# A change to a kernel

A Trainium2 kernel in raw Bass. Each change is traced through the code before it is run; then its result is given, and at the end why.

## The inputs

From the reference program:

~~~python
kernel_name = 'mk_conv_attn_hybrid_d4_conv_nchw512_r4_a5e32b'
~~~

The reference program's inputs, by name, type and shape:

~~~text
x: float32 [4, 128, 16, 16]
L0_conv_norm_gamma: float32 [128]
L0_conv_norm_beta: float32 [128]
L0_conv_wq: float32 [128, 128]
L0_conv_bq: float32 [128]
L0_conv_wk: float32 [128, 128]
L0_conv_bk: float32 [128]
L0_conv_wv: float32 [128, 128]
L0_conv_bv: float32 [128]
L0_conv_wp: float32 [128, 128]
L0_conv_bp: float32 [128]
L1_conv_squeeze_w: float32 [16, 128]
L1_conv_squeeze_b: float32 [16]
L1_conv_expand1x1_w: float32 [64, 16]
L1_conv_expand1x1_b: float32 [64]
L1_conv_expand3x3_w: float32 [64, 16, 3, 3]
L1_conv_expand3x3_b: float32 [64]
L2_attn_Wq: float32 [128, 128]
L2_attn_Wk: float32 [128, 128]
L2_attn_Wv: float32 [128, 128]
L2_attn_Wo: float32 [128, 128]
L2_ffn_weight: float32 [128, 128]
L2_ffn_bias: float32 [128]
L3_attn_W_K: float32 [8, 16, 128]
L3_attn_W_Q: float32 [8, 16, 128]
L3_attn_W_V: float32 [8, 16, 128]
L3_attn_W_O: float32 [128, 128]
L3_ffn_W_router: float32 [128, 8]
L3_ffn_W1: float32 [8, 128, 512]
L3_ffn_b1: float32 [8, 512]
L3_ffn_W2: float32 [8, 512, 128]
L3_ffn_b2: float32 [8, 128]
~~~

## The kernel

This version passes the check below. Parts that the changes do not touch are left out, as marked.

~~~python
from contextlib import ExitStack
import concourse.bass as bass
from concourse import mybir
ALU = mybir.AluOpType
ACT = mybir.ActivationFunctionType
AX = mybir.AxisListType
F32 = mybir.dt.float32
BF16 = mybir.dt.bfloat16
F32R = mybir.dt.float32r
U32 = mybir.dt.uint32
C = 128
B, HH, WW = 4, 16, 16
LANES = 2
T = HH * WW
TT = T // 128
NT = B * TT
HEADS, HD = 8, 16
HP = 32
HG = 4
SQ = 16
BAND_FROM = 64
PW = WW + 2
E, HID = 8, 512
HC = HID // 128
UNITS = 6
TOK = B * T
BLOCKS = 2 * E
RING = 4
PIECES = 4
NEG = -1e30
LARGEST = 3e38
ROUND = 1.5 * 2.0 ** 23
WIDTHS = dict(
# ... lines 34 to 38 left out
AT = {}
# ... lines 40 to 43 left out
PACKED = _at
FIRST = AT["wq"]
EARLY = AT["aq"]
GAMMA, BETA, BQ, BK, BV, BP, BSQ, BCONV = range(8)
def build(nc, x, packed, w1, w2, routes, out):
    with ExitStack() as ctx:
        attention_memory = ExitStack()
        def sb(name, shape, dt=F32, scope=ctx):
            return scope.enter_context(nc.sbuf_tensor(name, shape, dt))
        def each(name, shape, dt=F32, n=B, scope=ctx):
            return [sb(f"{name}{i}", shape, dt, scope) for i in range(n)]
        def sem(name):
            return ctx.enter_context(nc.semaphore(name))
        def sems(name, n=B):
            return [sem(f"{name}{i}") for i in range(n)]
        bank = [ctx.enter_context(nc.psum_tensor(f"bank{i}", [128, 512], F32)) for i in range(8)]
        two = [bank[4 * (n % 2) + 2 * (n // 2):][:2] for n in range(B)]
        lane = [bank[4 * (n % 2):][:4] for n in range(B)]
        h_bank = [lane[0][0], lane[0][1], lane[1][0], lane[1][1]]
        y_bank = [lane[0][3], lane[1][3]]
        r_bank = [h_bank[HC - 1], lane[0][2]]
        pk = sb("pk", [128, PACKED])
        def const(name, lo=0, hi=None):
            return pk[:, AT[name] + lo:AT[name] + (WIDTHS[name] if hi is None else hi)]
        def vec(i):
            return pk[:, AT["vecs"] + i:AT["vecs"] + i + 1]
        ident = const("ident")
        neghalf = sb("neghalf", [128, B])
        idle_work = sb("idle_work", [128, 512], BF16)
        bq_scaled = sb("bq_scaled", [128, 1])
        w_fold = sb("w_fold", [128, 128])
        b_fold = sb("b_fold", [128, 1])
        w_sum = sb("w_sum", [128, 2])
        w_mean = sb("w_mean", [128, 2])
        w_less = sb("w_less", [128, 128])
        w_eff = sb("w_eff", [128, 128])
        cmv = sb("cmv", [128, B, 2])
        csq = sb("csq", [128, B])
# ... lines 82 to 114 left out
        conv_memory = ExitStack()
        xs = each("xs", [128, T], scope=conv_memory)
        hn = each("hn", [128, T], scope=conv_memory)
        v0 = each("v0", [128, T], scope=conv_memory)
        x1 = each("x1", [128, T], scope=conv_memory)
        spad = each("spad", [96, HH + 2, PW], scope=conv_memory)
        conv_out = each("conv_out", [128, T], scope=conv_memory)
        conv_memory.close()
        w_hi += [sb(f"w_hi{e}", [128, 2, HID], F32R) for e in range(E // 2, E)]
        w_lo += [sb(f"w_lo{e}", [128, 2, HID], F32R) for e in range(E // 2, E)]
        prob = each("prob", [128, 2, 512], scope=attention_memory)
        probT = each("probT", [128, 2, 512], scope=attention_memory)
        early_prob = each("early_prob", [128, 512], n=2, scope=attention_memory)
        first_memory = ExitStack()
        q = each("q", [128, T], scope=first_memory)
        k = each("k", [128, T], scope=first_memory)
        first_memory.close()
        kM = each("kM", [128, HEADS, T], F32R, n=2, scope=attention_memory)
        rb = each("rb", [128, TT, HEADS, HD], n=2, scope=attention_memory)
        rT = each("rT", [128, T], n=2, scope=attention_memory)
        attnT = each("attnT", [128, TT, 128], n=2, scope=attention_memory)
        q_hi = each("q_hi", [128, 2, T], F32R, n=2, scope=attention_memory)
        q_lo = each("q_lo", [128, 2, T], F32R, n=2, scope=attention_memory)
        k_parts = each("k_parts", [128, 2, T], F32R, n=2, scope=attention_memory)
        attention_memory.close()
        hb = each("hb", [128, HC, 512], n=2)
        hhi = each("hhi", [128, HC, 512], F32R, n=2)
        hlo = each("hlo", [128, HC, 512], F32R, n=2)
        sb("outputs_of_attention", [128, 3 * 1024])
        yc = each("yc", [128, 512], n=2)
        comb_b = each("comb_b", [128, 512], n=RING)
        combT = sb("combT", [E, TOK])
        group_in = sem("group_in")
        consts_in, consts2_in, out_stored = (sem(n) for n in ("consts_in", "consts2_in", "out_stored"))
        x_in = sems("x_in")
        idle_work_ready = sem("idle_work_ready")
        w_in = sems("w_in", 2)
        dve_step, pool_pre, act_pre = sem("dve_step"), sem("pool_pre"), sem("act_pre")
# ... lines 153 to 173 left out
        s_full, max_ready, exp_done, pT_full, pT_ready = (
            sems(n) for n in ("s_full", "max_ready", "exp_done", "pT_full", "pT_ready"))
# ... lines 176 to 179 left out
        gap_ready, exp_gap, comb_ready, combT_full, combT_ready, routes_stored = (
            sem(n) for n in ("gap_ready", "exp_gap", "comb_ready", "combT_full", "combT_ready", "routes_stored"))
# ... lines 182 to 186 left out
        A_WQ, A_WK, A_WV, A_WO = ([const(f"{layer}{n}") for layer in "ac"] for n in "qkvo")
        A_MASK = [[const("band0"), const("band1")], [const("causal1", 128, 256), const("causal1")]]
        IS_LOW, SIGNED_SCALE = const("halves", 0, 1), const("halves", 1, 2)
        PAIRS = ((0, 1), (2, 3))
        LANE_NORMS = ((0, 0), (0, 1), (1, 0), (2, 0), (1, 1), (2, 1), (3, 0), (3, 1))
        LAST_NORM, LAST_ROUTES = 2, 6
        LAST_PARTS = (slice(0, 384), slice(384, 512))
        def normed(j, n):
            return LANE_NORMS.index((j, n // LANES)) + 1
        def passed(a, n):
            return a * (B // LANES) + n // LANES
        def earlier(a, n):
            return (a, n - LANES) if n >= LANES else (a - 1, n + LANES)
        def later(a, n):
            return (a, n + LANES) if n < LANES else (a + 1, n - LANES)
        def norm_bank(j, n):
            return (two[n][0], lane[n][2], lane[n][0], lane[n][2])[j]
        def logits_at(n):
            return lane[n][2][:, 0:TT * E]
        def other(n):
            return (n + 2) % B
        SCORE_BANKS = ((1, range(0, 2)), (0, range(0, 4)), (1, range(2, 4)),
                       (0, range(4, 8)), (1, range(4, 6)), (1, range(6, 8)))
        SECOND_HALF = next(u for u, (_, heads) in enumerate(SCORE_BANKS) if heads[0] >= HG)
        def unit_query(u):
            return SCORE_BANKS[u][0]
        def unit_heads(n, u):
            query, heads = SCORE_BANKS[u]
            return [h ^ (2 * (n % 2)) for h in heads] if query == 1 else list(heads)
        def prob_of(n, u):
            if unit_query(u) == 0:
                return early_prob[n % 2]
            return prob[n][:, sum(unit_query(v) for v in range(u)) % 2, :]
        def unit_keys(a, u):
            return slice(BAND_FROM if (a, unit_query(u)) == (0, 1) else 0, unit_width(u))
        def unit_width(u):
            return (unit_query(u) + 1) * 128
        def row(h):
            return HP * (h % HG) + HD * (h // HG)
        def opening_unit(n, r):
            return next(u for u in range(UNITS) if r in [h % HG for h in unit_heads(n, u)])
        def value_rows(n, kt, h):
            g, r = divmod(h, HG)
            return vh[n][:, kt, g * HG * HP + r * HP:g * HG * HP + (r + 1) * HP]
        def tiles(ap):
            return ap.rearrange("q (i c) -> q i c", i=TT)
        block = ctx.enter_context(nc.Block())
        @block.sync
        def _(sp):
# ... lines 236 to 239 left out
            def load_weights(e):
                raw = w_raw[e % 2]
                sp.dma_start(raw[:, 0, :], w1[e]).then_inc(w_in[e % 2], 16)
                sp.dma_start(raw[:, 1, :].rearrange("p (j c) -> p j c", j=HC),
                             w2[e].rearrange("(j p) c -> p j c", p=128)).then_inc(w_in[e % 2], 16)
            def load_gates(blk):
                h, e = divmod(blk, E)
                sp.dma_start(comb_b[blk % RING][:, :],
                             routes[e:e + 1, h * 512:(h + 1) * 512].to_broadcast([128, 512])
                             ).then_inc(comb_in[blk % RING], 16)
            def load_next_weights(e):
                sp.wait_ge(w_ready, PIECES * (e - 1))
                load_weights(e)
            def place_keys(a, n):
                l = n % 2
                sp.wait_ge(kM_zeroed[l], 1)
                sp.wait_ge(k_parts_ready[l], passed(a, n) + 1)
                for h in range(HG, HEADS):
                    rows = slice(HP * (h % HG), HP * (h % HG) + HP)
                    sp.dma_start(kM[l][rows, h, :].bitcast(F32), k_parts[l][rows, h // HG, :].bitcast(F32)
                                 ).then_inc(kM2_ready[l], 16)
# ... lines 261 to 292 left out
        def _(pool):
            G = nc.gpsimd
# ... lines 295 to 301 left out
            def zero_keys(l):
                if l == 0:
                    pool.wait_ge(s0_full, B)
                G.memset(kM[l][:, HG:HEADS, :].bitcast(F32), 0.0).then_inc(kM_zeroed[l], 1)
            zero_keys(1)
            def power(j, n):
                pool.wait_ge(ln_ve[n % 2], normed(j, n))
                G.tensor_tensor(rstd[n][:, :], mv[n][:, :, 1], neghalf[:, 0:TT], ALU.pow).then_inc(ln_rstd[n % 2], 1)
            def after_norm(j, n):
                pool.wait_ge(ln_h[n % 2], normed(j, n))
            def add_quantized(n):
                l, done = n % 2, n // 2
                pool.wait_ge(quantized[l], done + 1)
                y, z = fy[l], fz[l]
                G.tensor_tensor(z[:, :, :], z[:, :, :], y[:, :, :], ALU.subtract).then_inc(ffn_step[l], 1)
                pool.wait_ge(ffn_step[l], 2 * done + 1)
                G.tensor_tensor(z[:, :, :], z[:, :, :], y[:, :, :], ALU.add).then_inc(ffn_step[l], 1)
                pool.wait_ge(ffn_step[l], 2 * done + 2)
                G.tensor_tensor(t[n][:, :, :], t[n][:, :, :], z[:, :, :], ALU.add).then_inc(x3_ready[l], 1)
            def lower_tokens(n):
                cols = slice(n * T, (n + 1) * T)
                pool.wait_ge(lnT_ready[n % 2], normed(3, n))
                G.tensor_tensor(xlo[:, cols], hT[n][:, :], xhi[:, cols].bitcast(F32), ALU.subtract
                                ).then_inc(xlo_ready, 1)
            def masked_keys(a, n):
                pool.wait_ge(k_parts_ready[n % 2], passed(a, n) + 1)
                for h in unit_heads(n, 2):
                    last = G.tensor_scalar(kM[n % 2][:, h, :], k_parts[n % 2][:, 0, :].bitcast(F32),
                                           const("headmask", h, h + 1), 1.0, ALU.mult, ALU.mult)
                last.then_inc(kM_more_ready[n % 2], 1)
            for j in range(2):
                if j == 1:
                    zero_keys(0)
                for p, ns in enumerate(PAIRS):
                    pool.wait_ge(ve_ready, 2 * j + p + 1)
                    of = slice(ns[0], ns[-1] + 1)
                    G.tensor_tensor(grstd[:, of], gve[:, of], neghalf[:, of], ALU.pow).then_inc(rstd_ready, 1)
            def zero_unseen(n):
                pool.wait_ge(pT0_full, n + 1)
                G.memset(prob[n][:, 0:2, :].rearrange("q b (h k) -> q (b h) k", k=T)[:, :, 0:BAND_FROM], 0.0
                         ).then_inc(unseen_zeroed[n], 1)
            def split_weights(e, i):
                if i == 0:
                    pool.wait_ge(w_in[e % 2], 32 * (e // 2 + 1))
                if i == 0 and e >= E // 2:
                    pool.wait_ge(tok_full, B)
                layer, cols = i // 2, slice(i % 2 * 256, i % 2 * 256 + 256)
                G.tensor_copy(w_hi[e][:, layer, cols], w_raw[e % 2][:, layer, cols]).then_inc(w_upper, 1)
                pool.wait_ge(w_upper, e * PIECES + i + 1)
                G.tensor_tensor(w_lo[e][:, layer, cols], w_raw[e % 2][:, layer, cols],
                                w_hi[e][:, layer, cols].bitcast(F32), ALU.subtract).then_inc(w_ready, 1)
                pool.wait_ge(w_ready, e * PIECES + i + 1)
# ... lines 354 to 447 left out
        def _(act):
            act.dma_start(pk[:, 0:FIRST], packed[:, 0:FIRST]).then_inc(group_in, 16)
            act.dma_start(xs[B - 1][:, :], x[B - 1]).then_inc(x_in[B - 1], 16)
            act.wait_ge(group_in, 16)
            nc.scalar.activation(bq_scaled[:, :], vec(BQ), ACT.Copy, scale=float(C) ** -0.5).then_inc(act_pre, 1)
            act.wait_ge(act_pre, 1)
            act.wait_ge(pool_pre, 1 + 2 * B)
            def copy(dst, src, scale=1.0):
                return nc.scalar.activation(dst, src, ACT.Copy, scale=scale)
            def turned(j, n):
                act.wait_ge(lnT_full[n % 2], normed(j, n))
                if j == 3:
                    copy(xhi[:, n * T:(n + 1) * T], norm_bank(j, n)[:, 0:T])
                if j == 3:
                    copy(acc[:, n * T:(n + 1) * T], norm_bank(j, n)[:, T:2 * T])
                copy(hT[n][:, :], norm_bank(j, n)[:, 0:T]).then_inc(lnT_ready[n % 2], 1)
            def upper_keys(a, n):
                act.wait_ge(ak_full[n % 2], passed(a, n) + 1)
                copy(k_parts[n % 2][:, :, :], lane[n][1][:, :].rearrange("r (g t) -> r g t", g=2)
                     ).then_inc(k_hi_ready[n % 2], 1)
            def upper_queries(a, n):
                act.wait_ge(aq_full[n % 2], passed(a, n) + 1)
                if passed(a, n):
                    b, m = earlier(a, n)
                    act.wait_ge(s_full[m], (b + 1) * UNITS)
                copy(q_hi[n % 2][:, :, :], lane[n][0][:, :].rearrange("r (g t) -> r g t", g=2), SIGNED_SCALE
                     ).then_inc(q_hi_ready[n % 2], 1)
            def masked_keys(a, n):
                act.wait_ge(k_parts_ready[n % 2], passed(a, n) + 1)
                for h in unit_heads(n, 0):
                    last = copy(kM[n % 2][:, h, :], k_parts[n % 2][:, 0, :].bitcast(F32),
                                const("headmask", h, h + 1))
                last.then_inc(kM_ready[n % 2], 1)
            def exps(a, n, u):
                act.wait_ge(max_ready[n], a * UNITS + u + 1)
                if u >= 2:
                    act.wait_ge(pT_full[n], a * UNITS + u - 1)
                if a == 0 and u < 3 and unit_query(u) == 1:
                    act.wait_ge(unseen_zeroed[n], 1)
                width, keys = unit_width(u), unit_keys(a, u)
                for i, h in enumerate(unit_heads(n, u)):
                    of = slice(i * width + keys.start, i * width + keys.stop)
                    last = nc.scalar.activation(
                        prob_of(n, u)[:, of], lane[n][u % 2][:, of], ACT.Exp,
                        bias=negmax[n][:, unit_query(u), h:h + 1], scale=-1.0, accum_out=sums[n][:, unit_query(u), row(h) // HD:row(h) // HD + 1])
                last.then_inc(exp_done[n], 1)
            def probs_turned(a, n, u):
                act.wait_ge(pT_full[n], a * UNITS + u + 1)
                if u >= 2:
                    act.wait_ge(mixed[n % 2], passed(a, n) * UNITS + u - 1)
                copy(probT[n][:, u % 2, :], lane[n][2][:, :]).then_inc(pT_ready[n], 1)
            def exp_of_gap(h):
                act.wait_ge(gap_ready, h + 1)
                of = slice(h * NT // 2, (h + 1) * NT // 2)
                nc.scalar.activation(gap[:, of], gap[:, of], ACT.Exp).then_inc(exp_gap, 1)
            def turn_routes(h):
                act.wait_ge(combT_full, h + 1)
                copy(combT[:, h * 512:(h + 1) * 512], r_bank[h][0:E, :]).then_inc(combT_ready, 1)
# ... lines 506 to 517 left out
            def inverse_sums_turned(a, n):
                act.wait_ge(rT_full[n % 2], passed(a, n) + 1)
                copy(rT[n % 2][:, :], lane[n][2][:, 0:T]).then_inc(rT_ready[n % 2], 1)
            def first_queries(n):
                act.wait_ge(qk_full, n + 1)
                nc.scalar.activation(q[n][:, :], two[n][0][:, 0:T], ACT.Identity, bias=bq_scaled[:, :],
                                     scale=float(C) ** -0.5).then_inc(qk_ready, 1)
            def first_keys(n):
                act.wait_ge(qk_full, n + 1)
                nc.scalar.activation(k[n][:, :], two[n][0][:, T:2 * T], ACT.Identity, bias=vec(BK)
                                     ).then_inc(qk_ready, 1)
            def first_exps(n):
                act.wait_ge(max0_ready, n + 1)
                for i in range(TT):
                    last = nc.scalar.activation(
                        prob[n][:, 0, i * T:(i + 1) * T], two[n][0][:, i * T:(i + 1) * T], ACT.Exp,
                        bias=negmax[n][:, 0, i:i + 1], accum_out=sums[n][:, 0, i:i + 1])
                last.then_inc(exp0_done, 1)
            def first_probs_turned(n):
                act.wait_ge(pT0_full, n + 1)
                copy(probT[n][:, 0, :], two[n][1][:, :]).then_inc(pT0_ready, 1)
            def folded():
                act.wait_ge(fold_full, 1)
                copy(w_fold[:, :], two[1][1][:, 0:128])
                nc.scalar.activation(b_fold[:, :], two[1][1][:, 128:129], ACT.Identity, bias=vec(BP)
                                     ).then_inc(fold_ready, 1)
            def squeezed(n):
                act.wait_ge(sq_full, n + 1)
                for g in range(2):
                    last = nc.scalar.activation(
                        spad[n][32 * g:32 * g + 32, 1:HH + 1, 2 - g:2 - g + WW],
                        two[n][1][32 * g:32 * g + 32, 0:T].rearrange("c (y x) -> c y x", y=HH), ACT.Relu,
                        bias=vec(BSQ)[32 * g:32 * g + 32, :])
                last.then_inc(spad_ready, 1)
            def convolved(n):
                act.wait_ge(conv_full, n + 1)
                nc.scalar.activation(conv_out[n][:, :], two[n][0][:, 0:T], ACT.Relu, bias=vec(BCONV)
                                     ).then_inc(conv_ready, 1)
# ... lines 556 to 722 left out
        def _(pe):
            mm = nc.tensor.matmul
            def group_stats(j, p):
                pe.wait_ge(cs_ready, 2 * j + p + 1)
                ns = PAIRS[p]
                mm(two[ns[0]][1][:, 0:4], const("group"), cmv[:, ns[0]:ns[-1] + 1, :],
                   start=True, stop=True).then_inc(gs_ready, 1)
            def turn(j, n):
                pe.wait_ge(ln_h[n % 2], normed(j, n))
                if (j, n // 2) in ((0, 1), (1, 0), (1, 1), (3, 0)):
                    b, m = {0: (0, n - 2), 1: later(0, n), 3: (1, n + 2)}[j]
                    pe.wait_ge(pT_ready[m], b * UNITS + 1)
                if j == 2:
                    b, m = earlier(1, n)
                    pe.wait_ge(exp_done[m], b * UNITS + UNITS - 1)
                for i in range(TT):
                    last = nc.tensor.transpose(norm_bank(j, n)[:, i * 128:(i + 1) * 128], ht[n][:, i, :], ident)
                    if j == 3:
                        last = nc.tensor.transpose(norm_bank(j, n)[:, T + i * 128:T + (i + 1) * 128], t[n][:, i, :],
                                                   ident)
                last.then_inc(lnT_full[n % 2], 1)
            def product(j, n):
                pe.wait_ge(lnT_ready[n % 2], normed(j, n))
                if j == 1:
                    pe.wait_ge(w_eff_ready, 1)
                for i in range(TT):
                    if j == 1:
                        last = mm(lane[n][2][:, T + i * 128:T + (i + 1) * 128], hT[n][:, i * 128:(i + 1) * 128],
                                  w_eff[:, :], start=True, stop=True)
                    else:
                        last = mm(logits_at(n)[:, i * E:(i + 1) * E], hT[n][:, i * 128:(i + 1) * 128],
                                  const("router"), start=True, stop=True)
                last.then_inc((ffn_full if j == 1 else lg_full)[n % 2], 1)
            def project_keys(a, n):
                pe.wait_ge(lnT_ready[n % 2], normed(2 * a, n))
                if passed(a, n):
                    b, m = earlier(a, n)
                    pe.wait_ge(exp_done[m], (b + 1) * UNITS)
                for g in range(2):
                    last = mm(lane[n][1][:, g * T:(g + 1) * T], A_WK[a][:, g * 128:(g + 1) * 128], hT[n][:, :],
                              start=True, stop=True)
                last.then_inc(ak_full[n % 2], 1)
            def project_queries(a, n):
                pe.wait_ge(lnT_ready[n % 2], normed(2 * a, n))
                if passed(a, n):
                    b, m = earlier(a, n)
                    pe.wait_ge(exp_done[m], b * UNITS + UNITS - 1)
                for g in range(2):
                    last = mm(lane[n][0][:, g * T:(g + 1) * T], A_WQ[a][:, g * 128:(g + 1) * 128], hT[n][:, :],
                              start=True, stop=True)
                last.then_inc(aq_full[n % 2], 1)
            def values(a, n):
                pe.wait_ge(k_parts_ready[n % 2], passed(a, n) + 1)
                for i in range(TT):
                    last = mm(lane[n][1][:, i * 128:(i + 1) * 128], hT[n][:, i * 128:(i + 1) * 128], A_WV[a],
                              start=True, stop=True)
                last.then_inc(atv_full[n % 2], 1)
            def scores(a, n, u):
                if u == 0:
                    pe.wait_ge(q_lo_ready[n % 2], passed(a, n) + 1)
                if u == 0:
                    pe.wait_ge(kM_ready[n % 2], passed(a, n) + 1)
                if u == 1:
                    pe.wait_ge(kM_more_ready[n % 2], passed(a, n) + 1)
                if u == SECOND_HALF:
                    pe.wait_ge(kM2_ready[n % 2], HG * 16 * (passed(a, n) + 1))
                if u == 1:
                    pe.wait_ge(av_ready[n % 2], passed(a, n) + 1)
                if u >= 2:
                    pe.wait_ge(exp_done[n], a * UNITS + u - 1)
                width = unit_width(u)
                i, heads = unit_query(u), unit_heads(n, u)
                keys = unit_keys(a, u)
                dst = lane[n][u % 2][:, :].rearrange("q (h k) -> q h k", k=width)
                g = heads[0] // HG
                for part in (q_hi, q_lo):
                    last = mm(dst[:, :, keys], part[n % 2][:, g, i * 128:(i + 1) * 128],
                              kM[n % 2][:, heads[0]:heads[-1] + 1, keys],
                              start=(part is q_hi), stop=(part is q_lo), skip_group_check=True)
                last.then_inc(s_full[n], 1)
            def turn_probs(a, n, u):
                p = passed(a, n)
                pe.wait_ge(exp_done[n], a * UNITS + u + 1)
                if u > 0:
                    pe.wait_ge(pT_ready[n], a * UNITS + u)
                elif p:
                    pe.wait_ge(t_ready[n % 2], p)
                if u == 1:
# ... lines 811 to 814 left out
                for i in range(4):
                    last = nc.tensor.transpose(lane[n][2][:, i * 128:(i + 1) * 128],
                                               prob_of(n, u)[:, i * 128:(i + 1) * 128], ident)
                last.then_inc(pT_full[n], 1)
            def mix(a, ns, u):
                for n in ns:
                    p = passed(a, n)
                    pe.wait_ge(pT_ready[n], a * UNITS + u + 1)
                    if u == 0:
                        pe.wait_ge(av_ready[n % 2], p + 1)
# ... lines 825 to 832 left out
                for kt, i, n in products:
# ... lines 834 to 836 left out
                    at = (i * key_tiles + kt) * 128
                    last = mm(lane[n][3][HP * r:HP * r + HP, col:col + 128], value_rows(n, kt, h),
                              probT[n][:, u % 2, at:at + 128], start=(u == opening_unit(n, r) and kt == 0),
                              stop=(u, kt) == (UNITS - 1, key_tiles - 1), tile_position=(0, HP * r), skip_group_check=True)
                    if (kt, i) == (key_tiles - 1, 4 // key_tiles - 1):
                        last.then_inc(mixed[n % 2], 1)
            def turn_inverse_sums(a, n):
                pe.wait_ge(rb_ready[n % 2], passed(a, n) + 1)
                pe.wait_ge(pT_ready[n], (a + 1) * UNITS)
                for i in range(TT):
                    last = nc.tensor.transpose(lane[n][2][:, i * 128:(i + 1) * 128],
                                               rb[n % 2][:, i, :, :].rearrange("q h d -> q (h d)"), ident)
                last.then_inc(rT_full[n % 2], 1)
            def project_out(a, n):
                pe.wait_ge(attn_ready[n % 2], passed(a, n) + 1)
                for i in range(TT):
                    last = mm(lane[n][2][:, i * 128:(i + 1) * 128], attnT[n % 2][:, i, :], A_WO[a],
                              start=True, stop=True)
                last.then_inc(wo_full[n % 2], 1)
            def turn_routes(h):
                pe.wait_ge(comb_ready, h + 1)
                if h == 0:
                    pe.wait_ge(exp_done[3], 2 * UNITS)
                for i in range(NT // 2):
                    last = nc.tensor.transpose(r_bank[h][0:E, i * 128:(i + 1) * 128], comb[:, h * NT // 2 + i, :],
                                               ident)
                last.then_inc(combT_full, 1)
            def hidden(blk, chunks=range(HC)):
                h, e = divmod(blk, E)
                cols = slice(h * 512, (h + 1) * 512)
                if h == 0:
                    pe.wait_ge(w_ready, PIECES * (e + 1))
                if e == 0:
                    pe.wait_ge(xlo_ready, 2 * h + 2)
                for j in chunks:
                    if blk >= 1:
                        pe.wait_ge(h_ready, (blk - 1) * HC + j + 1)
                        if j % 2 == 0:
                            pe.wait_ge(hhi_ready[0], (blk - 1) * HC // 2 + j // 2 + 1)
                    elif j == HC - 1:
                        pe.wait_ge(combT_ready, 1)
                    else:
                        pe.wait_ge(exp_done[2 + j // 2], 2 * UNITS - 1 + j % 2)
                    chunk = slice(j * 128, (j + 1) * 128)
                    mm(h_bank[j][:, :], w_hi[e][:, 0, chunk], xhi[:, cols], start=True, stop=False)
                    mm(h_bank[j][:, :], w_hi[e][:, 0, chunk], xlo[:, cols], start=False, stop=False)
                    mm(h_bank[j][:, :], w_lo[e][:, 0, chunk], xhi[:, cols], start=False, stop=True).then_inc(h_full, 1)
            def down(blk, part=0, cols=slice(0, 512)):
                e, sums = blk % E, y_bank[(blk + part) % 2][:, cols]
                if blk >= 2:
                    pe.wait_ge(yc_ready, blk - 1 + part)
                for j in range(HC):
# ... lines 889 to 896 left out
            def keep_clock(free, times):
                for _ in range(times):
                    mm(free, idle_work[:, 0:128], idle_work[:, 0:free.shape[1]], start=True, stop=True)
            def first_project(n):
                pe.wait_ge(hn_ready, n + 1)
                mm(two[n][0][:, 0:T], const("wq"), hn[n][:, :], start=True, stop=True)
                mm(two[n][0][:, T:2 * T], const("wk"), hn[n][:, :], start=True, stop=True).then_inc(qk_full, 1)
            def first_values(n):
                pe.wait_ge(fold_ready, 1)
                for i in range(TT):
                    last = mm(two[n][1][:, i * 128:(i + 1) * 128], hn[n][:, i * 128:(i + 1) * 128], w_fold[:, :],
                              start=True, stop=True)
                last.then_inc(v_full, 1)
            def first_scores(n):
                pe.wait_ge(qk_ready, 2 * (n + 1))
                for i in range(TT):
                    last = mm(two[n][0][:, i * T:(i + 1) * T], q[n][:, i * 128:(i + 1) * 128], k[n][:, :],
                              start=True, stop=True)
                last.then_inc(s0_full, 1)
            def first_turn(n):
                pe.wait_ge(p0_ready, n + 1)
                pe.wait_ge(v_ready, n + 1)
                for kt in range(TT):
                    for i in range(TT):
                        last = nc.tensor.transpose(
                            two[n][1][:, kt * T + i * 128:kt * T + (i + 1) * 128],
                            prob[n][:, 0, i * T + kt * 128:i * T + (kt + 1) * 128], ident)
                last.then_inc(pT0_full, 1)
            def first_mix(n):
                pe.wait_ge(pT0_ready, n + 1)
                for kt in range(TT):
                    last = mm(two[n][0][:, 0:T], v0[n][:, kt * 128:(kt + 1) * 128],
                              probT[n][:, 0, kt * T:(kt + 1) * T], start=(kt == 0), stop=(kt == TT - 1))
                last.then_inc(av0_full, 1)
            def fold():
                mm(two[1][1][:, 0:128], const("wv"), const("wp"), start=True, stop=True)
                mm(two[1][1][:, 128:129], const("wp"), vec(BV), start=True, stop=True).then_inc(fold_full, 1)
            def turn_tokens(n):
                pe.wait_ge(x2_ready, n + 1)
                for i in range(TT):
                    last = nc.tensor.transpose(two[n][1][:, i * 128:(i + 1) * 128],
                                               x1[n][:, i * 128:(i + 1) * 128], ident)
                last.then_inc(tok_full, 1)
            def squeeze(n):
                pe.wait_ge(hn_ready, B + n + 1)
                mm(two[n][1][0:96, 0:T], const("squeeze"), hn[n][:, :], start=True, stop=True).then_inc(sq_full, 1)
            def convolve(n):
                pe.wait_ge(spad_ready, n + 1)
                pe.wait_ge(spad2_ready, n + 1)
                for dy in range(3):
                    last = mm(two[n][0][:, 0:T], const("conv")[0:96, dy * 128:(dy + 1) * 128],
                              spad[n][:, dy:dy + HH, 1:1 + WW], start=(dy == 0), stop=(dy == 2))
                last.then_inc(conv_full, 1)
            def weight_means():
                pe.wait_ge(w_sums_ready, 1)
                mm(two[0][1][:, 8:10], const("mean"), w_sum[:, :], start=True, stop=True).then_inc(w_means_ready, 1)
            rest_a = two[3][1][:, :]
            rest_b = two[0][0][:, :]
            pe.wait_ge(idle_work_ready, 1)
            keep_clock(rest_a, 8)
            pe.wait_ge(group_in, 16)
# ... lines 958 to 1202 left out
        def _(dve):
            V = nc.vector
            count = [0]
            done = {}
            def step(ins):
                count[0] += 1
                ins.then_inc(dve_step, 1)
                dve.wait_ge(dve_step, count[0])
            def mark(ins):
                count[0] += 1
                ins.then_inc(dve_step, 1)
                return count[0]
            def first_stats(j, n, src):
                if j == 0:
                    dve.wait_ge(x_in[n], 16)
                else:
                    dve.wait_ge(x1_ready, n + 1)
                done[n] = mark(V.bn_stats(stats[n][:, 0, 0:6], src[n][:, :]))
            def group_moments(j, p):
                ns = PAIRS[p]
                of = slice(ns[0], ns[-1] + 1)
                for n in ns:
                    dve.wait_ge(dve_step, done[n])
                    done[n] = mark(V.bn_aggr(cmv[:, n, :], stats[n][:, 0, 0:6]))
                dve.wait_ge(dve_step, done[ns[-1]])
                step(V.tensor_tensor(csq[:, of], cmv[:, of, 0], cmv[:, of, 0], ALU.mult))
                V.tensor_tensor(cmv[:, of, 1], cmv[:, of, 1], csq[:, of], ALU.add).then_inc(cs_ready, 1)
            def group_variance(j, p, eps):
                ns = PAIRS[p]
                of = slice(ns[0], ns[-1] + 1)
                dve.wait_ge(gs_ready, 2 * j + p + 1)
                step(V.tensor_copy(gmv[:, of, :], two[ns[0]][1][:, 0:4].rearrange("c (n s) -> c n s", n=2)))
                step(V.tensor_tensor(gsq[:, of], gmv[:, of, 0], gmv[:, of, 0], ALU.mult))
                V.scalar_tensor_tensor(gve[:, of], gmv[:, of, 1], eps, gsq[:, of], ALU.add, ALU.subtract
                                       ).then_inc(ve_ready, 1)
            def norm_variance(ns):
                done = {}
                for n in ns:
                    for i in range(TT):
                        last = V.bn_stats(stats[n][:, i, 0:6], t[n][:, i, :])
                    done[n] = mark(last)
                for n in ns:
                    dve.wait_ge(dve_step, done[n])
                    for i in range(TT):
                        last = V.bn_aggr(mv[n][:, i, :], stats[n][:, i, :])
                    last.then_inc(ln_ve[n % 2], 1)
            def norm(j, n):
                dve.wait_ge(ln_rstd[n % 2], normed(j, n))
                for i in range(TT):
                    last = V.tensor_scalar(ht[n][:, i, :], t[n][:, i, :], mv[n][:, i, 0:1], rstd[n][:, i:i + 1],
                                           ALU.subtract, ALU.mult)
                last.then_inc(ln_h[n % 2], 1)
            def lower_keys(a, n):
                dve.wait_ge(k_hi_ready[n % 2], passed(a, n) + 1)
                parts = k_parts[n % 2][:, :, :]
                V.scalar_tensor_tensor(parts, lane[n][1][:, :].rearrange("r (g t) -> r g t", g=2), IS_LOW,
                                       parts.bitcast(F32), ALU.mult, ALU.subtract).then_inc(k_parts_ready[n % 2], 1)
            def lower_queries(a, n):
                dve.wait_ge(q_hi_ready[n % 2], passed(a, n) + 1)
                V.scalar_tensor_tensor(q_lo[n % 2][:, :, :], lane[n][0][:, :].rearrange("r (g t) -> r g t", g=2),
                                       SIGNED_SCALE, q_hi[n % 2][:, :, :].bitcast(F32), ALU.mult, ALU.subtract
                                       ).then_inc(q_lo_ready[n % 2], 1)
            def masked_keys(a, n):
                dve.wait_ge(k_parts_ready[n % 2], passed(a, n) + 1)
                first = unit_heads(n, 0)[0]
                heads = slice(first, first + 2)
                shape = [128, 2, T]
                V.tensor_tensor(kM[n % 2][:, heads, :],
                                k_parts[n % 2][:, 0:1, :].bitcast(F32).to_broadcast(shape),
                                const("headmask")[:, heads].unsqueeze(2).to_broadcast(shape), ALU.mult
                                ).then_inc(kM_ready[n % 2], 1)
            def copy_values(a, n):
                dve.wait_ge(atv_full[n % 2], passed(a, n) + 1)
                halves = vh[n][:, :, :].rearrange("k t (g x) -> k (t g) x", g=2)[:, :, 0:HG * HP]
                V.tensor_copy(halves.rearrange("k s (r p) -> k s r p", p=HP)[:, :, :, 0:HD],
                              lane[n][1][:, 0:T].rearrange("k (s r d) -> k s r d", r=HG, d=HD)).then_inc(av_ready[n % 2], 1)
            def largest(a, n, u):
                dve.wait_ge(s_full[n], a * UNITS + u + 1)
                i, width, keys = unit_query(u), unit_width(u), unit_keys(a, u)
                for at, h in enumerate(unit_heads(n, u)):
                    of = slice(at * width + keys.start, at * width + keys.stop)
                    scored = lane[n][u % 2][:, of]
                    last = V.tensor_tensor_reduce(
                        out=scored, in0=scored, in1=A_MASK[a][i][:, keys], scale=-1.0, scalar=LARGEST,
                        op0=ALU.add, op1=ALU.min, accum_out=negmax[n][:, i, h:h + 1])
                last.then_inc(max_ready[n], 1)
            def best_experts(h):
                for ready in lg_ready:
                    dve.wait_ge(ready, h + 1)
                of = slice(h * NT // 2, (h + 1) * NT // 2)
                for i in range(h * NT // 2, (h + 1) * NT // 2):
                    last = V.max(top[:, i, :], lg[:, i, :])
                step(last)
                V.tensor_tensor(gap[:, of], top[:, of, 1], top[:, of, 0], ALU.subtract).then_inc(gap_ready, 1)
                for i in range(h * NT // 2, (h + 1) * NT // 2):
                    last = V.max_index(topi[:, i, :], top[:, i, :], lg[:, i, :])
                step(last)
                step(V.tensor_copy(topf[:, of, :], topi[:, of, 0:2]))
            def gates(h):
                of = slice(h * NT // 2, (h + 1) * NT // 2)
                shape = [128, NT // 2, E]
                def wide(ap):
                    return ap.unsqueeze(2).to_broadcast(shape)
                iota = const("iota").unsqueeze(1).to_broadcast(shape)
                dve.wait_ge(exp_gap, h + 1)
                step(V.tensor_scalar(den[:, of], gap[:, of], 1.0, None, ALU.add))
                step(V.reciprocal(gate[:, of, 0], den[:, of]))
                step(V.tensor_tensor(gate[:, of, 1], gap[:, of], gate[:, of, 0], ALU.mult))
                V.tensor_tensor(comb[:, of, :], iota, wide(topf[:, of, 0]), ALU.is_equal)
                step(V.tensor_tensor(oneh[:, of, :], iota, wide(topf[:, of, 1]), ALU.is_equal))
                V.tensor_tensor(comb[:, of, :], comb[:, of, :], wide(gate[:, of, 0]), ALU.mult)
                step(V.tensor_tensor(oneh[:, of, :], oneh[:, of, :], wide(gate[:, of, 1]), ALU.mult))
                V.tensor_tensor(comb[:, of, :], comb[:, of, :], oneh[:, of, :], ALU.add).then_inc(comb_ready, 1)
            def split_hidden(blk, chunks=range(HC)):
                if blk >= 2 and chunks[0] == 0:
                    dve.wait_ge(y_full, blk - 1)
                if blk == 0 and chunks[0] == 0:
                    for n in PAIRS[1]:
                        dve.wait_ge(pT_full[n], 2 * UNITS)
                for j in chunks:
                    dve.wait_ge(h_ready, blk * HC + j + 1)
# ... lines 1324 to 1328 left out
            def copy_probs(a, n, u):
                dve.wait_ge(pT_full[n], a * UNITS + u + 1)
                if u >= 2:
                    dve.wait_ge(mixed[n % 2], passed(a, n) * UNITS + u - 1)
                V.tensor_copy(probT[n][:, u % 2, :], lane[n][2][:, :]).then_inc(pT_ready[n], 1)
            def add_bias(n):
                dve.wait_ge(ffn_full[n % 2], n // 2 + 1)
                V.tensor_tensor(fy[n % 2][:, :, :], tiles(lane[n][2][:, T:2 * T]), tiles(const("fb")),
                                ALU.add).then_inc(ffn_copied[n % 2], 1)
            def quantized_variance(n):
                dve.wait_ge(x3_ready[n % 2], n // 2 + 1)
                norm_variance([n])
            def inverse_sums(a, n):
                dve.wait_ge(exp_done[n], (a + 1) * UNITS)
                step(V.reciprocal(rinv[n][:, :, :], sums[n][:, :, :]))
                V.tensor_copy(rb[n % 2][:, :, :, :], rinv[n][:, :, :].unsqueeze(3).to_broadcast([128, TT, HEADS, HD])
                              ).then_inc(rb_ready[n % 2], 1)
            def normalize(a, n):
                dve.wait_ge(rT_ready[n % 2], passed(a, n) + 1)
                dve.wait_ge(mixed[n % 2], (passed(a, n) + 1) * UNITS)
                V.tensor_tensor(attnT[n % 2][:, :, :], lane[n][3][:, 0:T].rearrange("d (n q) -> d n q", n=TT),
                                rT[n % 2][:, :].rearrange("d (n q) -> d n q", n=TT), ALU.mult).then_inc(attn_ready[n % 2], 1)
            def add_attention(a, n):
                l, p = n % 2, passed(a, n)
                dve.wait_ge(wo_full[l], p + 1)
                V.tensor_tensor(t[n][:, :, :], tiles(lane[n][2][:, 0:T]), t[n][:, :, :], ALU.add
                                ).then_inc(t_ready[l], 1)
                dve.wait_ge(t_ready[l], p + 1)
            def quantize(n):
                dve.wait_ge(ffn_copied[n % 2], n // 2 + 1)
                y, z = fy[n % 2], fz[n % 2]
                step(V.tensor_scalar(z[:, :, :], y[:, :, :], -1.0, 1.0, ALU.max, ALU.min))
                step(V.tensor_scalar(z[:, :, :], z[:, :, :], 7.0, ROUND, ALU.mult, ALU.add))
                V.tensor_scalar(z[:, :, :], z[:, :, :], ROUND, 1.0 / 7.0,
                                ALU.subtract, ALU.mult).then_inc(quantized[n % 2], 1)
            def logits(n):
                dve.wait_ge(lg_full[n % 2], n // 2 + 1)
                V.tensor_copy(lg[:, n * TT:(n + 1) * TT, :],
                              logits_at(n).rearrange("q (i e) -> q i e", i=TT)).then_inc(lg_ready[n % 2], 1)
            def affine(p):
                dve.wait_ge(rstd_ready, p + 1)
                for n in PAIRS[p]:
                    done[n] = mark(V.tensor_tensor(ga[:, n:n + 1], grstd[:, n:n + 1], vec(GAMMA), ALU.mult))
                for n in PAIRS[p]:
                    dve.wait_ge(dve_step, done[n])
                    done[n] = mark(V.scalar_tensor_tensor(gb[:, n:n + 1], gmv[:, n, 0:1], ga[:, n:n + 1], vec(BETA),
                                                          ALU.mult, ALU.subtract))
            def normed_input(n):
                dve.wait_ge(dve_step, done[n])
                V.tensor_scalar(hn[n][:, :], xs[n][:, :], ga[:, n:n + 1], gb[:, n:n + 1],
                                ALU.mult, ALU.subtract).then_inc(hn_ready, 1)
            def first_values(n):
                dve.wait_ge(v_full, n + 1)
                V.tensor_copy(v0[n][:, :], two[n][1][:, 0:T]).then_inc(v_ready, 1)
            def first_largest(n):
                dve.wait_ge(s0_full, n + 1)
                V.tensor_reduce(negmax[n][:, 0, 0:TT], two[n][0][:, :].rearrange("q (i k) -> q i k", i=TT),
                                AX.X, ALU.max, negate=True).then_inc(max0_ready, 1)
            def first_probs(n):
                dve.wait_ge(exp0_done, n + 1)
                step(V.reciprocal(rinv[n][:, 0, 0:TT], sums[n][:, 0, 0:TT]))
                for i in range(TT):
                    last = V.tensor_scalar(prob[n][:, 0, i * T:(i + 1) * T], prob[n][:, 0, i * T:(i + 1) * T],
                                           rinv[n][:, 0, i:i + 1], None, ALU.mult)
                last.then_inc(p0_ready, 1)
            def first_residual(n):
                dve.wait_ge(av0_full, n + 1)
                V.scalar_tensor_tensor(x1[n][:, :], two[n][0][:, 0:T], b_fold[:, :], xs[n][:, :], ALU.add, ALU.add
                                       ).then_inc(x1_ready, 1)
            def normed_residual(n):
                dve.wait_ge(rstd_ready, 2 + n // 2 + 1)
                V.tensor_scalar(hn[n][:, :], x1[n][:, :], gmv[:, n, 0:1], grstd[:, n:n + 1],
                                ALU.subtract, ALU.mult).then_inc(hn_ready, 1)
            def weight_sums():
                dve.wait_ge(consts2_in, 16)
                V.tensor_reduce(w_sum[:, 0:1], const("fw"), AX.X, ALU.add)
                V.tensor_reduce(w_sum[:, 1:2], const("fw"), AX.X, ALU.add, apply_absolute_value=True
                                ).then_inc(w_sums_ready, 1)
            def weight_means():
                dve.wait_ge(w_means_ready, 1)
                V.tensor_copy(w_mean[:, :], two[0][1][:, 8:10]).then_inc(w_mean_read, 1)
            def squeezed(n):
                if n == 0:
                    dve.wait_ge(pool_pre, 1 + 2 * B)
                dve.wait_ge(sq_full, n + 1)
                V.tensor_scalar(spad[n][64:96, 1:HH + 1, 0:WW],
                                two[n][1][64:96, 0:T].rearrange("c (y x) -> c y x", y=HH), vec(BSQ)[64:96, :], 0.0,
                                ALU.add, ALU.max).then_inc(spad2_ready, 1)
            def second_residual(n):
                dve.wait_ge(conv_ready, n + 1)
                V.tensor_tensor(x1[n][:, :], x1[n][:, :], conv_out[n][:, :], ALU.add).then_inc(x2_ready, 1)
            def tokens(ns):
                for n in ns:
                    dve.wait_ge(tok_full, n + 1)
                    done[n] = mark(V.tensor_copy(t[n][:, :, :], tiles(two[n][1][:, 0:T])))
                for n in ns:
                    dve.wait_ge(dve_step, done[n])
            V.memset(idle_work[:, :], 0.0).then_inc(idle_work_ready, 1)
            first_stats(0, 0, xs)
            first_stats(0, 1, xs)
            group_moments(0, 0)
            first_stats(0, 2, xs)
            first_stats(0, 3, xs)
            dve.wait_ge(group_in, 16)
            group_variance(0, 0, 1e-6)
            group_moments(0, 1)
            affine(0)
# ... lines 1436 to 1636 left out
            def weigh(blk, cols=slice(0, 512), part=0):
                dve.wait_ge(y_full, blk + 1 + part)
                dve.wait_ge(comb_in[blk % RING], 16 * (blk // RING + 1))
                V.scalar_tensor_tensor(yc[blk % 2][:, cols], y_bank[(blk + part) % 2][:, cols],
                                       const("b2", blk % E, blk % E + 1), comb_b[blk % RING][:, cols],
                                       ALU.add, ALU.mult).then_inc(yc_ready, 1)
            def add_up(blk, cols=slice(0, 512), weighed=0):
                dve.wait_ge(yc_ready, weighed or blk + 1)
                h = blk // E
                if blk % E == 0:
                    for l in range(LANES):
                        dve.wait_ge(lnT_ready[l], normed(3, 2 * h + l))
                sums_at = acc[:, h * 512 + cols.start:h * 512 + cols.stop]
                V.tensor_tensor(sums_at, sums_at, yc[blk % 2][:, cols], ALU.add).then_inc(acc_ready, 1)
# ... lines 1651 to 1673 left out
def kernel(**inputs):
# ... lines 1675 to 1679 left out
    def paired_rows(w):
        return w.reshape(2, HG, HD, 128).transpose(1, 0, 2, 3).reshape(128, 128)
    def twice(w):
        return np.repeat(w.reshape(128, HEADS, 1, HD), 2, axis=2).reshape(128, 256)
# ... lines 1684 to 1698 left out
    def mask(valid):
        return np.where(valid, 0.0, NEG).astype(f32)
# ... lines 1701 to 1704 left out
    parts = dict(
# ... lines 1706 to 1712 left out
        fw=a["L2_ffn_weight"], fb=np.tile(a["L2_ffn_bias"][None, :], (128, 2)),
# ... lines 1714 to 1719 left out
        iota=np.tile(np.arange(8, dtype=f32)[None, :], (128, 1)),
# ... lines 1721 to 1729 left out
    ins = [nc.dram_tensor(n, v.shape, F32, kind="ExternalInput").ap() for n, v in arrays.items()]
    out = nc.dram_tensor("out", (B, C, T), F32, kind="ExternalOutput").ap()
    routes = nc.dram_tensor("routes", (E, TOK), F32, kind="Internal").ap()
# ... lines 1733 to 1736 left out
~~~

## The check

Each version is built for the chip and then run in the instruction-level simulator with its race detector on. The run must end, and the outputs must be finite and agree with the reference within bounds. A version can fail by a data race, a semaphore race, a deadlock, NaN or inf, wrong values, a read of memory that it has not written, or a refusal by the build. The simulator fills memory that was never written with NaN and refuses most reads of bytes that still belong to an earlier tile.

## Change 1, to the kernel above

~~~diff
--- before.py
+++ after.py
@@ -69,7 +69,6 @@
             return pk[:, AT["vecs"] + i:AT["vecs"] + i + 1]
         ident = const("ident")
         neghalf = sb("neghalf", [128, B])
-        idle_work = sb("idle_work", [128, 512], BF16)
         bq_scaled = sb("bq_scaled", [128, 1])
         w_fold = sb("w_fold", [128, 128])
         b_fold = sb("b_fold", [128, 1])
@@ -133,6 +132,8 @@
         rb = each("rb", [128, TT, HEADS, HD], n=2, scope=attention_memory)
         rT = each("rT", [128, T], n=2, scope=attention_memory)
         attnT = each("attnT", [128, TT, 128], n=2, scope=attention_memory)
+        masked = each("masked", [128, 2, 512], n=2, scope=attention_memory)
+        idle_work = masked[0][:, 0, 0:256].bitcast(BF16)
         q_hi = each("q_hi", [128, 2, T], F32R, n=2, scope=attention_memory)
         q_lo = each("q_lo", [128, 2, T], F32R, n=2, scope=attention_memory)
         k_parts = each("k_parts", [128, 2, T], F32R, n=2, scope=attention_memory)
@@ -488,7 +489,7 @@
                 for i, h in enumerate(unit_heads(n, u)):
                     of = slice(i * width + keys.start, i * width + keys.stop)
                     last = nc.scalar.activation(
-                        prob_of(n, u)[:, of], lane[n][u % 2][:, of], ACT.Exp,
+                        prob_of(n, u)[:, of], masked[n % 2][:, u % 2, of], ACT.Exp,
                         bias=negmax[n][:, unit_query(u), h:h + 1], scale=-1.0, accum_out=sums[n][:, unit_query(u), row(h) // HD:row(h) // HD + 1])
                 last.then_inc(exp_done[n], 1)
             def probs_turned(a, n, u):
@@ -734,7 +735,7 @@
                     pe.wait_ge(pT_ready[m], b * UNITS + 1)
                 if j == 2:
                     b, m = earlier(1, n)
-                    pe.wait_ge(exp_done[m], b * UNITS + UNITS - 1)
+                    pe.wait_ge(max_ready[m], b * UNITS + UNITS - 1)
                 for i in range(TT):
                     last = nc.tensor.transpose(norm_bank(j, n)[:, i * 128:(i + 1) * 128], ht[n][:, i, :], ident)
                     if j == 3:
@@ -757,7 +758,7 @@
                 pe.wait_ge(lnT_ready[n % 2], normed(2 * a, n))
                 if passed(a, n):
                     b, m = earlier(a, n)
-                    pe.wait_ge(exp_done[m], (b + 1) * UNITS)
+                    pe.wait_ge(max_ready[m], (b + 1) * UNITS)
                 for g in range(2):
                     last = mm(lane[n][1][:, g * T:(g + 1) * T], A_WK[a][:, g * 128:(g + 1) * 128], hT[n][:, :],
                               start=True, stop=True)
@@ -766,7 +767,7 @@
                 pe.wait_ge(lnT_ready[n % 2], normed(2 * a, n))
                 if passed(a, n):
                     b, m = earlier(a, n)
-                    pe.wait_ge(exp_done[m], b * UNITS + UNITS - 1)
+                    pe.wait_ge(max_ready[m], b * UNITS + UNITS - 1)
                 for g in range(2):
                     last = mm(lane[n][0][:, g * T:(g + 1) * T], A_WQ[a][:, g * 128:(g + 1) * 128], hT[n][:, :],
                               start=True, stop=True)
@@ -789,7 +790,7 @@
                 if u == 1:
                     pe.wait_ge(av_ready[n % 2], passed(a, n) + 1)
                 if u >= 2:
-                    pe.wait_ge(exp_done[n], a * UNITS + u - 1)
+                    pe.wait_ge(max_ready[n], a * UNITS + u - 1)
                 width = unit_width(u)
                 i, heads = unit_query(u), unit_heads(n, u)
                 keys = unit_keys(a, u)
@@ -856,7 +857,7 @@
             def turn_routes(h):
                 pe.wait_ge(comb_ready, h + 1)
                 if h == 0:
-                    pe.wait_ge(exp_done[3], 2 * UNITS)
+                    pe.wait_ge(max_ready[3], 2 * UNITS)
                 for i in range(NT // 2):
                     last = nc.tensor.transpose(r_bank[h][0:E, i * 128:(i + 1) * 128], comb[:, h * NT // 2 + i, :],
                                                ident)
@@ -876,7 +877,7 @@
                     elif j == HC - 1:
                         pe.wait_ge(combT_ready, 1)
                     else:
-                        pe.wait_ge(exp_done[2 + j // 2], 2 * UNITS - 1 + j % 2)
+                        pe.wait_ge(max_ready[2 + j // 2], 2 * UNITS - 1 + j % 2)
                     chunk = slice(j * 128, (j + 1) * 128)
                     mm(h_bank[j][:, :], w_hi[e][:, 0, chunk], xhi[:, cols], start=True, stop=False)
                     mm(h_bank[j][:, :], w_hi[e][:, 0, chunk], xlo[:, cols], start=False, stop=False)
@@ -1278,12 +1279,17 @@
                               lane[n][1][:, 0:T].rearrange("k (s r d) -> k s r d", r=HG, d=HD)).then_inc(av_ready[n % 2], 1)
             def largest(a, n, u):
                 dve.wait_ge(s_full[n], a * UNITS + u + 1)
+                if u >= 2:
+                    dve.wait_ge(exp_done[n], a * UNITS + u - 1)
+                elif passed(a, n):
+                    b, m = earlier(a, n)
+                    dve.wait_ge(exp_done[m], b * UNITS + UNITS - 1 + u)
                 i, width, keys = unit_query(u), unit_width(u), unit_keys(a, u)
                 for at, h in enumerate(unit_heads(n, u)):
                     of = slice(at * width + keys.start, at * width + keys.stop)
                     scored = lane[n][u % 2][:, of]
                     last = V.tensor_tensor_reduce(
-                        out=scored, in0=scored, in1=A_MASK[a][i][:, keys], scale=-1.0, scalar=LARGEST,
+                        out=masked[n % 2][:, u % 2, of], in0=scored, in1=A_MASK[a][i][:, keys], scale=-1.0, scalar=LARGEST,
                         op0=ALU.add, op1=ALU.min, accum_out=negmax[n][:, i, h:h + 1])
                 last.then_inc(max_ready[n], 1)
             def best_experts(h):
@@ -1423,7 +1429,7 @@
                     done[n] = mark(V.tensor_copy(t[n][:, :, :], tiles(two[n][1][:, 0:T])))
                 for n in ns:
                     dve.wait_ge(dve_step, done[n])
-            V.memset(idle_work[:, :], 0.0).then_inc(idle_work_ready, 1)
+            V.memset(idle_work, 0.0).then_inc(idle_work_ready, 1)
             first_stats(0, 0, xs)
             first_stats(0, 1, xs)
             group_moments(0, 0)
~~~

### Trace

1. Hunks in order.
 - `idle_work` as its own SBUF tensor (1 KiB per partition) goes.
 - `masked`, two tensors of [128, 2, 512] F32 (4 KiB each), enters `attention_memory` after `attnT`; `idle_work` becomes a BF16 view of `masked[0][:, 0, 0:256]`.
 - `exps` reads `masked[n % 2][:, u % 2, of]` instead of `lane[n][u % 2]`.
 - In `turn`, `project_keys`, `project_queries`, `scores`, `turn_routes` and `hidden`, PE waits move from `exp_done` to `max_ready` with the same counts.
 - `largest` gains waits on `exp_done` and writes `masked`, no longer PSUM.
 - The memset takes the new view.

2. Operands. 256 F32 words are 1024 bytes, or 512 BF16, so `idle_work[:, 0:128]` and `idle_work[:, 0:free.shape[1]]` keep their widths. `tensor_tensor_reduce` has in0 in PSUM, the mask in SBUF and out in SBUF: one PSUM tensor input, within the rule in the Trainium skill's PSUM page. `of` is at most 512 wide and fits a `masked` half. The exp reads SBUF F32. All legal.

3. Does every exp read bytes that its `largest` wrote? Both build `of` from `unit_width` and `unit_keys`. At a=0, u=0 (query 1, width 256, two heads) both use 64:256 and 320:512. At u=1 both use 0:128 through 384:512. `max_ready[n] >= a * UNITS + u + 1` precedes the exp. Index `n % 2, u % 2` agrees. Nothing unwritten is read.

4. Is a half of `masked` overwritten before its exp finishes? For u=2, `dve.wait_ge(exp_done[n], a * UNITS + 1)` means unit 0 is done; u=5 waits for count 4, unit 3. For (0,2), u=0: `earlier` is (0,0), count 0+6-1+0=5, unit 4, the last even one; u=1 waits for 6, unit 5. For (1,1): earlier (0,3), counts 5 and 6. For (1,3): earlier (1,1), counts 11 and 12. Every reuse, across images of one lane too, is covered.

5. Is a PSUM bank released too early by `max_ready`? The only reader of scores is now DVE. `scores` at u=2 waits for count 1, so bank `lane[n][0]` has been read; u=5 waits for 4. `project_queries` waits for 5, unit 4 in bank 0; `project_keys` waits for 6, unit 5 in bank 1. `turn(2, n)` uses `lane[n][0]` and waits for 5. `hidden(0)` at j=0,1,2 waits for image 2 at 11, 12 and image 3 at 11, matching `h_bank` banks 0, 1, 4. j=3 is `r_bank[0]`, behind `turn_routes`, which waits for `max_ready[3]` 12. No bank is shared by two engines.

6. Can the new DVE waits close a cycle? In the old code `scores(u)` waited for exp u-2 before it gave `s_full`, and `project_keys` and `project_queries` waited for exps 6 and 5 of the earlier pass. `largest` therefore already stood behind these same exps. The new waits state the same order later in the chain, and the PE waits are weaker. No deadlock arises.

7. Does the weakening expose something exp_done ordered indirectly? `early_prob[l]` is written at u=1 without a `pT_full` wait; its previous reader is `turn_probs(b, m, 3)`. Exp(b,m,5) needs `pT_full[m]` at 6b+4, which is that turn, and `largest(a,n,1)` waits for exp(b,m,5). Closed. `negmax[n]` is reused at a=1 behind the earlier pass's exps and after (0,n) fed `t[n]`. `kM` and `k_parts` are rewritten after `project_keys`, which follows `max_ready` 6, hence the scores that read them. `q_hi` keeps its `s_full` wait.

8. Overlays, in KiB from the start of `attention_memory`, taking the allocation as a stack. `prob` 0-16, `probT` 16-32, `early_prob` 32-36, `kM` 36-52, `rb` 52-54, `rT` 54-56, `attnT` 56-58, `masked` 58-66, `q_hi` 66-70, `q_lo` 70-74, `k_parts` 74-78. The later set: `hb` 0-16, `hhi` 16-32, `hlo` 32-48, the reserve 48-60, `yc` 60-64, `comb_b` 64-72, `combT` 72-76. New overlaps: `yc` with `masked`; `comb_b[0]` (64-66) with `masked[1][:, 1, :]`; the other `comb_b` with `q_hi` and `q_lo[0]`; `combT` with `q_lo[1]` and `k_parts[0]`.

9. Can `yc` overwrite a live `masked`? `weigh(0)` waits for `y_full`, from `down(0)`, fed by `split_hidden(0)`, which waits for `pT_full[2]` and `pT_full[3]` at 12. Those turns waited for `exp_done` 12 of each. All exps are done. Closed.

10. Can the gate DMA reach `comb_b[0]` while exp(1,3,5) reads the same 64-66? `turn_routes(0)` on PE now waits only for `max_ready[3]`, not for that exp. The gates come through ACT's copy into `combT`, and ACT is strict FIFO by the Trainium skill's TensorE page. The old PE wait was `exp_done[3]` at 12; had ACT's copy stood before exps(1,3,5), the passing code would have deadlocked. ACT's copy therefore follows that exp in ACT order, and the route store and gate load follow its `combT_ready`.

11. `combT` and the remaining `comb_b` over `q_lo`, `q_hi` and `k_parts[0]`: for lane 1, PE's wait on `max_ready[3]` 12 follows the last score. For lane 0, its scores (and behind `kM_ready`, `kM_more_ready` and `kM2_ready` the readers of `k_parts[0]`) must stand before `turn_routes(0)` in PE's order. That order lies in left-out lines; lanes 0 and 1 running side by side makes it likely.

12. Is `idle_work` ever read after `masked[0]` takes scores? The memset precedes `idle_work_ready`, which PE waits on before `keep_clock(rest_a, 8)`. Scores on PE follow earlier idle matmuls, matmuls complete in program order, and `largest(0,0,0)` waits for `s_full`. So every idle matmul issued before the first attention scores is safe. A `keep_clock` after them could race with DVE; the remaining calls are in left-out lines. The printed names `rest_a` and `rest_b` are first-phase banks, both needed by attention later, which points to early use only. First-phase `q` and `k` sit at 36-44, clear of the view.

13. Space: the peak grows from 76 to 78 KiB in this area, less 1 KiB for the old `idle_work`: net 1 KiB. The total cannot be formed.

14. Weighing: no printed line gives a failure. The riskiest new access is exp(1,3,5) reading `masked[1]` under `comb_b[0]`, closed by ACT's order before `combT_ready`. What remains is a late `keep_clock` or an unusual PE order, either of which could be a data race. The forecast is a pass.

Verdict before the run: it passes the check (chance of passing: 76 in 100).

### Result

The version passed the check. It also gave the right result on a Trainium2 chip.

## Why change 1 passed

A near version failed with a data race:

~~~text
RaceCondition: Single-core race (core 0)
WRITE(combT) without proper synchronization with prior op READ(masked0) which is Activation instruction #247, but this WRITE is only synchronized with Activation instructions through #244.
Prior Instruction I-920 : ACT Activation wait:S[pT_full2]>=10 out=[dt.float32@prob2_set+512:[[1024, 128], [1, 256]], dt.float32@sums2_set+13:[[16, 128], [1, 1]]] in=[dt.float32@masked0_set+512:[[1024, 128], [1, 256]], dt.float32@negmax2_set+14:[[16, 128], [1, 1]], -1, 0] func=ActivationFunctionType.Exp 
[cut]
~~~

From that version to this one:

~~~diff
--- before.py
+++ after.py
@@ -133,9 +133,9 @@
         rT = each("rT", [128, T], n=2, scope=attention_memory)
         attnT = each("attnT", [128, TT, 128], n=2, scope=attention_memory)
+        masked = each("masked", [128, 2, 512], n=2, scope=attention_memory)
+        idle_work = masked[0][:, 0, 0:256].bitcast(BF16)
         q_hi = each("q_hi", [128, 2, T], F32R, n=2, scope=attention_memory)
         q_lo = each("q_lo", [128, 2, T], F32R, n=2, scope=attention_memory)
         k_parts = each("k_parts", [128, 2, T], F32R, n=2, scope=attention_memory)
-        masked = each("masked", [128, 2, 512], n=2, scope=attention_memory)
-        idle_work = masked[0][:, 0, 0:256].bitcast(BF16)
         attention_memory.close()
         hb = each("hb", [128, HC, 512], n=2)
~~~

The weaker `pe.wait_ge(max_ready[3], 2 * UNITS)` in `turn_routes` does not cover the exps, and the old wait on `exp_done[3]` would not have covered exp(1,2,5) either, which ACT issues after exp(1,3,5). It shows that the last `largest` ran, not that the exps after it ended: `largest(1,3,5)` waits only for `exp_done[3]` at 10. Memory that ACT reads from `masked` must therefore not be reused on that wait.

The near version allocated `masked` after `k_parts`, at 70-78 KiB of the overlay. `combT` at 72-76 then covered `masked[0][:, 1, :]`. The message names a read of `masked0_set+512` with `pT_full2` at 10 and `negmax2_set+14`: exp(1,2,5), head 6. The write is likely ACT's `copy(combT[...])`, the only printed one; it was ordered only through #244, while the read is #247.

Here the two `masked` lines stand before `q_hi`, at 58-66. `combT` now covers `q_lo[1]` and `k_parts[0]`, read before the scores finish. Above `masked` lie `yc`, held behind `dve.wait_ge(pT_full[n], 2 * UNITS)`, and `comb_b[0]`, whose gates come after ACT's `combT_ready`.

The deciding rule comes from the code and the message: bytes that compute instructions read need, before they are reused, a wait or an explicit drain covering the last read on each engine. If the writer is ACT, queue order alone did not satisfy the checker.

The trace in hindsight. The forecast was right. Steps 8 to 10 decided it: the overlay, then the waits over `masked`. Recounted, 58-66 for `masked`, 60-64 for `yc`, 64-72 for `comb_b` and 72-76 for `combT` hold, as do counts 5, 6, 11 and 12.

Step 5 is false in "No bank is shared by two engines": PE writes and DVE reads `lane[n][u % 2]`, ordered by `s_full` and `max_ready`. Its counts 5 and 6 for `project_queries`, `project_keys` and `turn(2, n)` hold only where `earlier` gives pass 0; for images 2 and 3 at a=1 and in `turn(2, n)` the counts are 11 and 12, with the same banks. Step 7 is inexact too: the scores read `kM`, not `k_parts`, whose readers stand behind `kM_ready`, `kM_more_ready` and `kM2_ready`, which the scores wait for.

Step 10 inferred ACT's order from the old wait, and its store and gate-load waits are left out. Step 9 leaned on the left-out body of `down`. Step 11's "likely" and step 12's early use of `keep_clock` were guesses; the pass reports no race there. The build also settles step 13's unformed total.

To carry over. When a wait is weakened from the final reader to an intermediate stage, place the new buffer in the overlay map and check, for each later tensor over it, that a wait covers the buffer's last read.
